# A change to a kernel

A Trainium2 kernel in raw Bass. Each change is traced through the code before it is run; then its result is given, and at the end why.

## The inputs

The reference program's inputs, by name, type and shape:

~~~text
L0_attn_x: float32 [4, 1024, 256]
L0_attn_wq: float32 [256, 256]
L0_attn_bq: float32 [256]
L0_attn_wk: float32 [256, 256]
L0_attn_bk: float32 [256]
L0_attn_wv: float32 [256, 256]
L0_attn_bv: float32 [256]
L0_attn_wo: float32 [256, 256]
L0_attn_bo: float32 [256]
L0_ffn_wqkv: float32 [2, 256, 1536]
L0_ffn_q_scale: float32 [2, 64]
L0_ffn_k_scale: float32 [2, 64]
L0_ffn_wo: float32 [2, 512, 256]
L0_ffn_ln_g: float32 [2, 256]
L0_ffn_ln_b: float32 [2, 256]
L0_ffn_w1: float32 [2, 256, 1364]
L0_ffn_b1: float32 [2, 1364]
L0_ffn_w2: float32 [2, 682, 256]
L0_ffn_b2: float32 [2, 256]
~~~

## The kernel

This version passes the check below. Parts that the changes do not touch are left out, as marked.

~~~python
import concourse.bass as bass
import numpy as np
from concourse import mybir
from contextlib import ExitStack
F32 = mybir.dt.float32
F32R = mybir.dt.float32r
BF16 = mybir.dt.bfloat16
ALU = mybir.AluOpType
ACT = mybir.ActivationFunctionType
AX = mybir.AxisListType
P = 128
B, T, D = 4, 1024, 256
KD = D // P
NT = T // P
CH = 512
NC = T // CH
TC = CH // P
H1, HD1 = 16, 16
HG = 4
NG = H1 // HG
GF = HG * HD1
VW = 32
TERMS = ((0, 0), (0, 1), (0, 2), (1, 0), (1, 1), (2, 0))
STK = len(TERMS) * HD1
DEPTH, H2, HD2, WIN = 2, 8, 64, 128
INNER = H2 * HD2
HID = int(D * 4 * 2 / 3)
QK_SCALE = 8.0
HT = -(-HID // P)
# ... lines 30 to 41 left out
    def __init__(self, sem, per, credit=0):
        self.sem, self.per, self.credit = sem, per, credit
    def of(self, iteration, item):
        return iteration * self.per + (item + 1 + self.credit)
def wait_apart(eng, passed, sem, value):
    eng.wait_ge(sem, value)
    eng.sem_inc(passed, 1)
def prepare(nc, x_all, ident, neg_half, passed, a):
    with ExitStack() as ctx:
        sb = lambda name, shape, dt=F32: ctx.enter_context(nc.sbuf_tensor(name, shape, dt))
        ps = lambda name, shape: ctx.enter_context(nc.psum_tensor(name, shape, F32))
        sem = lambda name: ctx.enter_context(nc.semaphore(name))
# ... lines 54 to 86 left out
        NI = NC * 2 * KD
# ... lines 88 to 91 left out
        mid_ready = Count(sem("mid_ready"), NI, 2)
# ... lines 93 to 140 left out
        def _(dve):
# ... lines 142 to 144 left out
            dve.sem_inc(mid_ready.sem, mid_ready.credit)
# ... lines 146 to 152 left out
            def averages(b):
                wait_apart(dve, passed, counted.sem, counted.of(b, NT - 1))
                for t in range(NT):
                    dve.bn_aggr(mean_var[:, t, :], stats[:, t, :]).then_inc(averaged.sem, 1)
            def take_over(b):
# ... lines 158 to 162 left out
                wait_apart(dve, passed, moved.sem, moved.of(b, 1))
            def normalise(b, t):
                dve.wait_ge(turned_ready.sem, turned_ready.of(b, t - 2))
                dve.tensor_scalar(xn[:, t % 2, :], x_all[:, bass.ds(b * NT + t, 1), :], mean[:, t:t + 1],
                                  rstd[:, t:t + 1], ALU.subtract, ALU.mult).then_inc(xn_ready.sem, 1)
# ... lines 168 to 176 left out
            def mid_low(b, i):
                dve.wait_ge(rest_ready.sem, rest_ready.of(b, i))
                dve.tensor_copy(parts[:, i % 4, 1, :], rest[:, i % 4, :]).then_inc(mid_ready.sem, 1)
                dve.wait_ge(mid_ready.sem, mid_ready.of(b, i))
# ... lines 181 to 210 left out
            dve.tensor_scalar(b_qk[:, 0:KD], b_qk[:, 0:KD], HD1 ** -0.5, None, ALU.mult).then_inc(scaled_bias, 1)
# ... lines 212 to 215 left out
        def _(pool):
            pool.sem_inc(rest_ready.sem, rest_ready.credit)
            def deviations(b):
                pool.wait_ge(averaged.sem, averaged.of(b, NT - 1))
                wait_apart(pool, passed, moved.sem, moved.of(b, -1))
# ... lines 221 to 264 left out
        def _(pe):
# ... lines 266 to 268 left out
            def turn(b, t):
                pe.wait_ge(xn_ready.sem, xn_ready.of(b, t))
                pe.wait_ge(xn_t_ready.sem, xn_t_ready.of(b, t - 2))
                for k in range(KD):
                    mm = pe.transpose(turned[t % 2][:, k * P:(k + 1) * P], xn[:, t % 2, k * P:(k + 1) * P], ident[:, :])
# ... lines 274 to 305 left out
NS = len(SETS)
# ... lines 307 to 309 left out
PIECES = [(qt, k0, min(CH, (qt + 1) * P - k0)) for qt in range(NT) for k0 in range(0, (qt + 1) * P, CH)]
NP = len(PIECES)
# ... lines 312 to 332 left out
def causal_attention(nc, x_all, ident, ident_b, causal_b, passed, a):
    with ExitStack() as ctx:
        sb = lambda name, shape, dt=F32: ctx.enter_context(nc.sbuf_tensor(name, shape, dt))
        ps = lambda name: ctx.enter_context(nc.psum_tensor(name, [P, CH], F32))
        sem = lambda name: ctx.enter_context(nc.semaphore(name))
# ... lines 338 to 346 left out
        inv_sum = sb("inv_sum", [P, NC, TC, HG])
# ... lines 348 to 357 left out
        s_ps = [ps(f"s_ps{i}") for i in range(3)]
        o_ps, ot_ps = ps("o_ps"), ps("ot_ps")
        shift_ps = ot_ps
        def count(name, items, credit=0):
            return Count(sem(name), SLOTS * items, credit)
        st_ready = count("st_ready", NS * HG)
        exp_done = count("exp_done", NS * HG, 8)
        masked = count("masked", len(DIAGONAL))
        pv_done = count("pv_done", NS, 3)
        s_ready = count("s_ready", NP * HG)
# ... lines 368 to 373 left out
        o_copied = count("o_copied", NC, 1)
# ... lines 375 to 465 left out
        def _(pe):
# ... lines 467 to 470 left out
            def score_piece(group, i):
                slot, h, (qt, k0, kw) = group[1], i // NP, PIECES[i % NP]
                pe.wait_ge(piece_done.sem, when(piece_done, group, NP * HG, i - 3))
                last = k0 + kw == (qt + 1) * P
                mm = pe.matmul(s_ps[i % 3][:, 0:kw], q_stack[0:STK, slot, h, qt * P:(qt + 1) * P],
                               k_stack[0:STK, slot, h, k0:k0 + kw], start=True, stop=not last)
                if last:
                    mm = pe.matmul(s_ps[i % 3][:, kw - P:kw], ident_b[:, :], causal_b[:, :], start=False, stop=True)
                mm.then_inc(s_ready.sem, 1)
# ... lines 480 to 483 left out
            def shifted_score(group, i):
# ... lines 485 to 489 left out
                pe.wait_ge(exp_done.sem, when(exp_done, group, NS * HG, i - 3))
# ... lines 491 to 493 left out
            def add_values(group, n):
# ... lines 495 to 497 left out
                pe.wait_ge(exp_done.sem, when(exp_done, group, NS * HG, n * HG + HG - 1))
                if n in DIAGONAL:
                    pe.wait_ge(masked.sem, when(masked, group, len(DIAGONAL), DIAGONAL.index(n)))
                if kt == 0:
                    pe.wait_ge(o_copied.sem, when(o_copied, group, NC, c - 1))
                for h in range(HG):
                    mm = pe.matmul(o_ps[h * VW:(h + 1) * VW, q0:CH], v_sb[:, slot, kt, h * VW:(h + 1) * VW],
                                   probs[:, n % 3, h, q0:CH], start=kt == 0, stop=kt == (c + 1) * TC - 1,
                                   tile_position=(0, h * VW))
                mm.then_inc(pv_done.sem, 1)
            def turn_output(group, c):
                pe.wait_ge(o_copied.sem, when(o_copied, group, NC, c))
                for j in range(TC):
                    mm = pe.transpose(ot_ps[:, j * P:(j + 1) * P], o_sb[:, c, j * P:(j + 1) * P], ident[:, :])
# ... lines 512 to 554 left out
        def _(act):
            for c in (exp_done, o_copied):
# ... lines 557 to 560 left out
            def exponential(group, i):
# ... lines 562 to 566 left out
                act.activation(probs[:, n % 3, h, q0:CH], st_ps[i % 3][:, q0:CH], ACT.Exp).then_inc(exp_done.sem, 1)
            def copy_output(group, c):
                act.wait_ge(pv_done.sem, when(pv_done, group, NS, (NS if c else TC) - 1))
                act.copy(o_sb[:, c, :], o_ps[:, :]).then_inc(o_copied.sem, 1)
            def high_parts(l):
# ... lines 572 to 574 left out
                for i in range(4):
                    cols = slice(i * PIECE, (i + 1) * PIECE)
# ... lines 577 to 596 left out
        def _(dve):
            for c in (piece_done, att_ready):
                dve.sem_inc(c.sem, c.credit)
            def reduce_piece(group, i):
                h, (qt, k0, kw) = i // NP, PIECES[i % NP]
                dve.wait_ge(s_ready.sem, when(s_ready, group, NP * HG, i))
                dve.tensor_reduce(piece_negmax[:, h, i % NP:i % NP + 1], s_ps[i % 3][:, 0:kw], AX.X, ALU.max,
# ... lines 604 to 606 left out
            def join(group, half):
                h = slice(half * HALF, (half + 1) * HALF)
# ... lines 609 to 618 left out
            def normalise(group, c):
                ot = ot_ps[:, :].rearrange("p (t h w) -> p t h w", t=TC, h=HG)
                dve.wait_ge(ot_ready.sem, when(ot_ready, group, NC, c))
                dve.reciprocal(inv_sum[:, c], ot[:, :, :, HD1]).then_inc(summed.sem, 1)
                dve.wait_ge(summed.sem, when(summed, group, NC, c))
                dve.wait_ge(att_stored[c], (group[0] * SLOTS + group[1]) * 16 + 16)
                dve.tensor_tensor(att[:, c], ot[:, :, :, 0:HD1],
                                  inv_sum[:, c].unsqueeze(3).to_broadcast([P, TC, HG, HD1]),
                                  ALU.mult).then_inc(att_ready.sem, 1)
# ... lines 628 to 645 left out
        def _(pool):
# ... lines 647 to 654 left out
            def low_parts(l):
                for i in range(4):
                    cols = slice(i * PIECE, (i + 1) * PIECE)
# ... lines 658 to 660 left out
            def group_work(group, previous, following):
                for n in DIAGONAL:
                    q0 = first_query(*SETS[n])
                    wait_apart(pool, passed, exp_done.sem, when(exp_done, group, NS * HG, n * HG + HG - 1))
# ... lines 665 to 674 left out
def project_causal(nc, x_all, ident, neg_half, passed, a):
    with ExitStack() as ctx:
        sb = lambda name, shape, dt=F32: ctx.enter_context(nc.sbuf_tensor(name, shape, dt))
        ps = lambda name: ctx.enter_context(nc.psum_tensor(name, [P, CH], F32))
        sem = lambda name: ctx.enter_context(nc.semaphore(name))
        count = lambda name, credit=0, per=NT: Count(sem(name), per, credit)
# ... lines 681 to 751 left out
        def _(pe):
# ... lines 753 to 755 left out
            def turn_att(b, t):
                pe.wait_ge(att_in[t % 4], b * (16 * NT // 4) + 16 * (t // 4 + 1))
                pe.wait_ge(att_t_ready.sem, att_t_ready.of(b, t - 2))
                for k in range(KD):
                    mm = pe.transpose(at_ps[t % 2][:, k * P:(k + 1) * P], att[:, t % 4, 2 * k:2 * k + 2, :], ident[:, :])
# ... lines 761 to 768 left out
            def turn_x(b, t):
                pe.wait_ge(xn_ready.sem, xn_ready.of(b, t))
                pe.wait_ge(xt_copied.sem, xt_copied.of(b, t - 2))
                for k in range(KD):
                    mm = pe.transpose(xt_ps[t % 2][:, k * P:(k + 1) * P], xn[:, t % 2, k * P:(k + 1) * P], ident[:, :])
# ... lines 774 to 800 left out
        def _(pool):
            def deviation(b, t):
                wait_apart(pool, passed, averaged.sem, averaged.of(b, t))
# ... lines 804 to 814 left out
        def _(dve):
# ... lines 816 to 826 left out
            def average(b, t):
                wait_apart(dve, passed, counted.sem, counted.of(b, t))
                dve.bn_aggr(mean_var[:, t % 4, :], stats[:, t % 2, :]).then_inc(averaged.sem, 1)
            def normalise(b, t):
                dve.wait_ge(rstd_ready.sem, rstd_ready.of(b, t))
                dve.wait_ge(xt_ready.sem, xt_ready.of(b, t - 2))
                dve.tensor_scalar(xn[:, t % 2, :], x1[:, t % 4, :], mean_var[:, t % 4, 0:1], rstd[:, t % 4:t % 4 + 1],
                                  ALU.subtract, ALU.mult).then_inc(xn_ready.sem, 1)
# ... lines 835 to 839 left out
PAIRS = H2 // 2
PW = 2 * WIN
WPC = CH // WIN
UNITS = NT * PAIRS
GROUPS = UNITS // 2
AHEAD = 3
PARTS = ((0, 0), (0, 1), (1, 0))
GS = 4
EARLY = 2
VR = 6
OUT_AT, NORM_AT = 5 * PAIRS + 1, 6 * PAIRS
LAST = DEPTH * B - 1
def place(u, h):
    q = u % PAIRS
    return q // 2 * 2 + h, q % 2
def layers(nc, ident, neg_half, passed, a):
    with ExitStack() as ctx:
        sb = lambda name, shape, dt=F32: ctx.enter_context(nc.sbuf_tensor(name, shape, dt))
        sem = lambda name: ctx.enter_context(nc.semaphore(name))
        count = lambda name, per, credit=0: Count(sem(name), per, credit)
        qkv_ps = ctx.enter_context(nc.psum_tensor("qkv_ps", [P, 3 * CH], F32))
        turn_ps, s0, s1, pt_ps, o_ps = [ctx.enter_context(nc.psum_tensor(n, [P, CH], F32))
                                        for n in ("turn_ps2", "s2_ps0", "s2_ps1", "pt_ps2", "o_ps2")]
        q_ps, v_ps, s_ps = qkv_ps[:, 0:2 * CH], qkv_ps[:, 2 * CH:3 * CH], (s0, s1)
        ln_ps = (qkv_ps[:, 0:CH], qkv_ps[:, CH:2 * CH])
        pair = ((s0, s1), (pt_ps, o_ps))
# ... lines 866 to 870 left out
        w_down = lambda part, j, m: w_ffn[:, part, DOWN0 + j * D + m * P:DOWN0 + j * D + (m + 1) * P]
        b_up = sb("b_up", [P, 2, HT])
        b_down = sb("b_down", [P, KD])
        ln_g = sb("ln_g", [P, KD])
        ln_b = sb("ln_b", [P, KD])
        head_scale = sb("head_scale", [P, 4, HD2])
        turn_by = sb("turn_by", [P, NT, 4, HD2])
        band = sb("band", [P, PW])
        x_in = sb("x_in", [P, KD, T + 1])
        x_mid = sb("x_mid", [P, KD, T + 1])
        squares = sb("squares", [P, 2 * INNER])
        inv_norm = sb("inv_norm", [P, 2 * H2])
        sum_sq = sb("sum_sq", [P, 2, 2 * H2])
        qn = sb("qn", [P, 2 * INNER])
        rot_c = sb("rot_c", [P, 2 * INNER])
        rot_s = sb("rot_s", [P, 2 * INNER])
        q_t = sb("q_t", [P, 2, PAIRS, P])
        k_t = sb("k_t", [P, PAIRS, T])
# ... lines 889 to 896 stand in the diff
        mean_var = sb("mean_var2", [P, NT, 2])
        var_eps = sb("var_eps2", [P, NT])
        rstd = sb("rstd2", [P, NT])
        hn = sb("hn", [P, TC, D])
        full_t = lambda k: hn[:, :, :].rearrange("p t d -> p (t d)")[:, k * CH:(k + 1) * CH]
        hn_t = sb("hn_t", [P, 2, KD, CH], F32R)
        gate = sb("gate", [P, GS, CH])
        hidden = sb("hidden", [P, 2, HT, CH], F32R)
        fin = sb("fin", [P, TC, D])
        qkv_weights_in = sem("qkv_weights_in")
        ffn_weights_in = sem("ffn_weights_in")
        parts_in = sem("parts_in")
        qkv_go = count("qkv_go", 1)
        tables_go = count("tables_go", 1)
        ffn_go = count("ffn_go", 1)
        x_loaded = sem("x_loaded")
        tables_in = sem("tables_in")
        pads = sem("pads")
        scaled_tables = count("scaled_tables", 1, 1)
        q_ready = count("q_ready", NT)
        v_ready = count("v_ready2", NT, 1)
        squared = count("squared", NT, 1)
        v_copied = count("v_copied2", NT, 1)
        summed = count("summed2", NT)
        clamped = count("clamped", NT, 1)
        inv_ready = count("inv_ready", NT)
        qn_ready = count("qn_ready", NT, 1)
        cos_ready = count("cos_ready", NT, 1)
        sin_ready = count("sin_ready", 4 * NT, 4)
        rot_ready = count("rot_ready", NT, 2)
        turned = count("turned2", 2 * NT, 4)
        turn_copied = count("turn_copied", 2 * NT, 1)
# ... lines 929 to 936 stand in the diff
        o_copied = count("o_copied2", NT, 1)
        wo_ready = count("wo_ready", NC * KD, 4)
        mid_ready = count("mid_ready2", NC * KD, 4)
        ln_ready = count("ln_ready", NC * 2)
        counted = count("counted2", NT)
        averaged = count("averaged2", NT)
        var_ready = count("var_ready2", NC)
        rstd_ready = count("rstd_ready2", NC)
        hn_ready = count("hn_ready", NT)
        back_ready = count("back_ready", NC * KD, 1)
        hn_t_ready = count("hn_t_ready", NC * KD, 1)
        hn_t_split = count("hn_t_split", NC * KD, 1)
        up_ready = count("up_ready", NC * HT)
        gelu_done = count("gelu_done", NC * HT)
        hidden_ready = count("hidden_ready", NC * HT, 2)
        hidden_high = count("hidden_high", NC * HT)
        hidden_split = count("hidden_split", NC * HT, GS)
        down_ready = count("down_ready", NC * KD)
        out_ready = count("out_ready", NC * KD, 2)
# ... lines 956 to 958 left out
        fin_added = count("fin_added", 2 * NC)
# ... lines 960 to 962 left out
        def _(sp):
            def load_qkv_weights(l):
                dmas = [(w_qkv[:, :, :], a["wqkv"][l].rearrange("(k p) n -> p k n", p=P))]
                half = HD2 // 2
                for j, name in ((0, "q_scale"), (2, "k_scale")):
                    dmas += [(head_scale[:, j, :], a[name][l].partition_broadcast(P)),
                             (head_scale[:, j + 1, 0:half], a[name][l, half:HD2].partition_broadcast(P)),
                             (head_scale[:, j + 1, half:HD2], a[name][l, 0:half].partition_broadcast(P))]
# ... lines 971 to 997 left out
            def store_fin(it, c):
                sp.wait_ge(fin_added.sem, fin_added.of(it - B, 2 * c + 1))
# ... lines 1000 to 1015 left out
            for it in range(DEPTH * B):
# ... lines 1017 to 1028 left out
                if it < LAST:
                    sp.wait_ge(rot_ready.sem, rot_ready.of(it, NT - 1))
                    load_tables()
                    sp.wait_ge(mid_ready.sem, mid_ready.of(it, NC * KD - 1))
# ... lines 1033 to 1039 left out
                if it < B:
                    for c in range(NC):
                        for k in range(KD):
                            sp.wait_ge(out_ready.sem, out_ready.of(it, c * KD + k))
# ... lines 1044 to 1056 left out
        def _(pe):
            for c in (v_ready, turned, s_ready, pt_ready, pv_done, wo_ready, back_ready):
                pe.sem_inc(c.sem, c.credit)
            pe.wait_ge(pads, 3)
            def project(it, w, part):
                if w == 0 and part == 0:
                    pe.wait_ge(qkv_go.sem, qkv_go.of(it, 0))
                    pe.wait_ge(hn_t_ready.sem, hn_t_ready.of(it, -1))
                if part < 2:
                    pe.wait_ge(qn_ready.sem, qn_ready.of(it, w - 1))
                else:
                    pe.wait_ge(v_copied.sem, v_copied.of(it, w - 1))
                for k in range(KD):
                    mm = pe.matmul(qkv_ps[:, part * CH:(part + 1) * CH], x_in[:, k, w * P:(w + 1) * P],
                                   w_qkv[:, k, part * INNER:(part + 1) * INNER], start=k == 0, stop=k == KD - 1)
                if part == 1:
                    mm.then_inc(q_ready.sem, 1)
                if part == 2:
                    mm.then_inc(v_ready.sem, 1)
            def final_tiles(it, c, j, bank):
                pe.wait_ge(out_ready.sem, out_ready.of(it, (c + 1) * KD - 1))
                for t in range(2):
                    for k in range(KD):
                        at = k + c * CH + (2 * j + t) * P
                        mm = pe.transpose(bank[:, (t * KD + k) * P:(t * KD + k + 1) * P], x_mid[:, k, at:at + P],
# ... lines 1082 to 1115 stand in the diff
                mm.then_inc(wo_ready.sem, 1)
            def tokens_first(it, c):
                pe.wait_ge(mid_ready.sem, mid_ready.of(it, (c + 1) * KD - 1))
                for t in range(TC):
                    for k in range(KD):
                        mm = pe.transpose(ln_ps[t // 2][:, (t % 2) * D + k * P:(t % 2) * D + (k + 1) * P],
                                          x_mid[:, k, c * CH + t * P:c * CH + (t + 1) * P], ident[:, :])
                    if t % 2:
                        mm.then_inc(ln_ready.sem, 1)
            def features_first(it, c):
                pe.wait_ge(hn_ready.sem, hn_ready.of(it, (c + 1) * TC - 1))
                for k in range(KD):
                    for t in range(TC):
                        mm = pe.transpose(ln_ps[k][:, t * P:(t + 1) * P], hn[:, t, k * P:(k + 1) * P],
                                          ident[:, :])
                    mm.then_inc(back_ready.sem, 1)
            def up(it, c, j):
                i = c * HT + j
                pe.wait_ge(hn_t_split.sem, hn_t_split.of(it, (c + 1) * KD - 1))
                if i == 0:
                    pe.wait_ge(s_masked.sem, s_masked.of(it, 2 * UNITS - 1))
                elif i == 1:
                    pe.wait_ge(pt_copied.sem, pt_copied.of(it, UNITS - 1))
                    pe.wait_ge(o_copied.sem, o_copied.of(it, NT - 1))
                elif i == HT:
                    pe.wait_ge(hidden_ready.sem, hidden_ready.of(it, i - 1))
                elif i == HT + 1:
                    pe.wait_ge(out_ready.sem, out_ready.of(it, KD - 1))
                elif i > 1:
                    pe.wait_ge(hidden_ready.sem, hidden_ready.of(it, i - 2))
                outs = [(0, j, P), (1, HT - 1 + j, P)] if j < HT - 1 else [(0, UT - 1, GL + HL)]
                for bank, tile, rows in outs:
                    steps = [(k, w, h) for k in range(KD) for w, h in PARTS]
                    for n, (k, w, h) in enumerate(steps):
                        mm = pe.matmul(up_pair(c, j)[bank][0:rows, :], w_up(w, k, tile)[:, 0:rows], hn_t[:, h, k, :],
                                       start=n == 0, stop=n == len(steps) - 1)
                mm.then_inc(up_ready.sem, 1)
# ... lines 1153 to 1159 stand in the diff
                    for h in range(2):
                        for kt in range(0 if w else 1, 2):
# ... lines 1162 to 1169 stand in the diff
                        pe.wait_ge(o_copied.sem, o_copied.of(it, w - 1))
                    for h in range(2):
                        for kt in range(0 if w else 1, 2):
                            for u in (2 * g, 2 * g + 1):
                                p, side = place(u, h)
                                head = 2 * p + side
                                mm = pe.matmul(o_ps[side * HD2:(side + 1) * HD2, p * P:(p + 1) * P],
                                               v_sb[:, (w - 1 + kt) % VR, head * HD2:(head + 1) * HD2],
                                               p_t[:, u % 4, h, kt, :], start=kt == (0 if w else 1), stop=kt == 1,
                                               tile_position=(0, side * HD2))
# ... lines 1180 to 1194 stand in the diff
                        project_out(it, 0, u - OUT_AT)
                    if u == NORM_AT:
                        tokens_first(it, 0)
                    if u == NORM_AT + 5:
                        features_first(it, 0)
                    if u == UNITS:
                        up(it, 0, 0)
                    if u >= 4 and u % 2 == 0:
                        values((u - 4) // 2)
            def feed_forward(it, more):
                def down(c, m):
                    pe.wait_ge(hidden_split.sem, hidden_split.of(it, (c + 1) * HT - 2))
                    steps = [(j, w, h) for j in range(HT) for w, h in PARTS]
                    for n, (j, w, h) in enumerate(steps):
                        rows = P if j < HT - 1 else HL
                        if n == (HT - 1) * len(PARTS):
                            pe.wait_ge(hidden_split.sem, hidden_split.of(it, (c + 1) * HT - 1))
                        mm = pe.matmul(pair[c][m][:, :], w_down(w, j, m)[0:rows], hidden[0:rows, h, j, :],
                                       start=n == 0, stop=n == len(steps) - 1)
# ... lines 1214 to 1218 left out
                def turn_next(j):
                    if more:
                        if it >= B and j == 0:
                            pe.wait_ge(fin_added.sem, fin_added.of(it - B, 0))
# ... lines 1223 to 1231 left out
                project_next(0)
                down(0, 1)
                up(it, 1, 0)
                up(it, 1, 1)
                if it >= B:
                    pe.wait_ge(turn_copied.sem, turn_copied.of(it, 2 * NT - 1))
                    final_tiles(it, 0, 0, turn_ps)
                project_next(1)
                turn_next(0)
                up(it, 1, 2)
                turn_next(1)
                up(it, 1, 3)
                up(it, 1, 4)
                if it >= B:
                    if more:
                        pe.wait_ge(turn_copied.sem, turn_copied.of(it + 1, 1))
                    else:
                        pe.wait_ge(fin_added.sem, fin_added.of(it - B, 0))
                    final_tiles(it, 0, 1, turn_ps)
# ... lines 1251 to 1258 stand in the diff
                    for j in range(2):
                        final_tiles(it, 1, j, ln_ps[j])
            for w in range(AHEAD):
                for part in range(3):
                    project(0, w, part)
# ... lines 1264 to 1271 stand in the diff
            attention(LAST)
            feed_forward(LAST, False)
        @block.scalar
        def _(act):
            for c in (squared, v_copied, turn_copied, pt_copied, o_copied, hn_t_ready):
                act.sem_inc(c.sem, c.credit)
            def square(it, w):
                act.wait_ge(q_ready.sem, q_ready.of(it, w))
                act.wait_ge(clamped.sem, clamped.of(it, w - 1))
                act.activation(squares[:, :], q_ps, ACT.Square).then_inc(squared.sem, 1)
            def copy_v(it, w):
                act.wait_ge(v_ready.sem, v_ready.of(it, w))
                if w >= VR:
                    act.wait_ge(pv_done.sem, pv_done.of(it, (w - VR + 2) * PAIRS // 2 - 1))
                act.copy(v_sb[:, w % VR, :], v_ps).then_inc(v_copied.sem, 1)
            def copy_turned(it, w, j):
                act.wait_ge(turned.sem, turned.of(it, 2 * w + j))
                if j == 0:
                    act.wait_ge(s_ready.sem, s_ready.of(it, (w - 1) * PAIRS - 1))
# ... lines 1291 to 1302 stand in the diff
                    for out in (full_t(k), hn_t[:, 0, k, :]):
                        ins = act.activation(out, ln_ps[k], ACT.Identity, bias=ln_b[:, k:k + 1], scale=ln_g[:, k:k + 1])
                    ins.then_inc(hn_t_ready.sem, 1)
            def attention(it):
                def copy_probs(u):
                    k0 = 0 if u // PAIRS else 1
                    act.wait_ge(pt_ready.sem, pt_ready.of(it, u))
                    act.wait_ge(pv_done.sem, pv_done.of(it, u // 2 - 2))
                    act.copy(p_t[:, u % 4, :, k0:2, :],
                             pt_ps[:, :].rearrange("p (h k t) -> p h k t", h=2, k=2)[:, :, k0:2, :])\
                       .then_inc(pt_copied.sem, 1)
                def copy_output(w):
                    act.wait_ge(pv_done.sem, pv_done.of(it, (w + 1) * PAIRS // 2 - 1))
                    if w == 0:
                        act.wait_ge(wo_ready.sem, wo_ready.of(it, -1))
                    act.copy(o_t[:, :, w * P:(w + 1) * P], o_ps[:, :].rearrange("p (h t) -> p h t", h=PAIRS))\
                       .then_inc(o_copied.sem, 1)
                for u in range(UNITS + 3):
                    w, p = u // PAIRS, u % PAIRS
                    if 2 <= u < UNITS + 2:
                        copy_probs(u - 2)
                    if EARLY <= u < UNITS:
# ... lines 1325 to 1331 left out
                    if u >= PAIRS + 2 and (u - 2) % PAIRS == 0:
                        copy_output((u - 2) // PAIRS - 1)
                    if u == NORM_AT + 6:
                        scale_norm(it, 0)
            def feed_forward(it, more):
                def gelu(c, j):
# ... lines 1338 to 1340 left out
                    act.wait_ge(hidden_split.sem, hidden_split.of(it, i - GS))
# ... lines 1342 to 1344 left out
                def high(c, j):
                    rows = P if j < HT - 1 else HL
                    act.wait_ge(hidden_ready.sem, hidden_ready.of(it, c * HT + j))
# ... lines 1348 to 1373 left out
                if more:
                    for u in range(EARLY):
# ... lines 1376 to 1382 left out
            for u in range(EARLY):
# ... lines 1384 to 1390 left out
        def _(pool):
# ... lines 1392 to 1397 left out
            pool.affine_select(out=band[:, 0:WIN], in_=band[:, 0:WIN], compare_op=ALU.is_ge, fill=BIG, base=0,
                               pattern=[[1, WIN]], channel_multiplier=-1).then_inc(pads, 1)
            pool.affine_select(out=band[:, WIN:PW], in_=band[:, WIN:PW], compare_op=ALU.is_ge, fill=BIG, base=0,
                               pattern=[[-1, WIN]], channel_multiplier=1).then_inc(pads, 1)
            def scale_tables(it):
                pool.wait_ge(tables_go.sem, tables_go.of(it, 0))
                for w in range(NT):
                    ins = pool.tensor_tensor(turn_by[:, w], turn_by[:, w], head_scale[:, :, :], ALU.mult)
                ins.then_inc(scaled_tables.sem, 1)
                pool.wait_ge(scaled_tables.sem, scaled_tables.of(it, 0))
            def norms(it, w):
                wait_apart(pool, passed, summed.sem, summed.of(it, w))
# ... lines 1410 to 1413 left out
            def rotate(it, w):
                pool.wait_ge(qn_ready.sem, qn_ready.of(it, w))
                pool.wait_ge(turned.sem, turned.of(it, 2 * w - 1))
                heads = lambda t, j: t[:, j * INNER:(j + 1) * INNER].rearrange("p (h d) -> p h d", h=H2)
                for j in range(2):
                    ins = pool.tensor_tensor(heads(rot_c, j), heads(qn, j), turn_by[:, w, 2 * j, :].unsqueeze(1)
                                             .to_broadcast([P, H2, HD2]), ALU.mult)
                ins.then_inc(cos_ready.sem, 1)
                pool.wait_ge(cos_ready.sem, cos_ready.of(it, w))
                pool.wait_ge(sin_ready.sem, sin_ready.of(it, 4 * w + 3))
                pool.tensor_tensor(rot_c[:, :], rot_c[:, :], rot_s[:, :], ALU.add).then_inc(rot_ready.sem, 1)
            def deviations(it, c):
                t = slice(c * TC, (c + 1) * TC)
                wait_apart(pool, passed, averaged.sem, averaged.of(it, (c + 1) * TC - 1))
# ... lines 1428 to 1445 left out
                if more:
                    first_windows(it + 1)
            def load_ffn_weights(l):
                for part in range(2):
                    pool.dma_start(w_ffn[:, part, :], a["ffn_weights"][l, part]).then_inc(parts_in, 16)
            first_windows(0)
            load_ffn_weights(0)
            for it in range(B - 1):
                attention(it)
                feed_forward(it, True)
            attention(B - 1)
            feed_forward(B - 1, True)
            pool.wait_ge(down_ready.sem, down_ready.of(B - 1, NC * KD - 1))
            load_ffn_weights(1)
            for b in range(B - 1):
                attention(b + B)
                feed_forward(b + B, True)
            attention(LAST)
# ... lines 1464 to 1470 stand in the diff
            def sums(it, w):
                dve.wait_ge(squared.sem, squared.of(it, w))
                dve.wait_ge(clamped.sem, clamped.of(it, w - 1))
                dve.tensor_reduce(sum_sq[:, 0, :], heads(squares[:, :]), AX.X, ALU.add).then_inc(summed.sem, 1)
            def unit_vectors(it, w):
                dve.wait_ge(inv_ready.sem, inv_ready.of(it, w))
                dve.wait_ge(cos_ready.sem, cos_ready.of(it, w - 1))
                dve.wait_ge(sin_ready.sem, sin_ready.of(it, 4 * w - 1))
                dve.tensor_tensor(heads(qn[:, :]), heads(q_ps), inv_norm[:, :].unsqueeze(2)
                                  .to_broadcast([P, 2 * H2, HD2]), ALU.mult).then_inc(qn_ready.sem, 1)
            def times_sin(it, w):
                if w == 0:
                    dve.wait_ge(scaled_tables.sem, scaled_tables.of(it, 0))
                dve.wait_ge(qn_ready.sem, qn_ready.of(it, w))
                dve.wait_ge(rot_ready.sem, rot_ready.of(it, w - 1))
                half = HD2 // 2
                for j in range(2):
                    src = heads(qn[:, j * INNER:(j + 1) * INNER])
                    dst = heads(rot_s[:, j * INNER:(j + 1) * INNER])
                    for to in range(2):
                        o, i = slice(to * half, (to + 1) * half), slice((1 - to) * half, (2 - to) * half)
                        dve.tensor_tensor(dst[:, :, o], src[:, :, i], turn_by[:, w, 2 * j + 1, o].unsqueeze(1)
                                          .to_broadcast([P, H2, half]), ALU.mult).then_inc(sin_ready.sem, 1)
            def mask_scores(it, u):
                k0 = 0 if u // PAIRS else WIN
                for h in range(2):
                    if h == 0:
                        wait_apart(dve, passed, s_ready.sem, s_ready.of(it, u))
                        wait_apart(dve, passed, pt_ready.sem, pt_ready.of(it, u - 4))
                    dve.tensor_tensor_reduce(p_sb[:, u % 4, h, k0:PW], s_ps[u % 2][:, h * PW + k0:(h + 1) * PW],
                                             band[:, k0:PW], 1.0, BIG, ALU.add, ALU.min,
                                             negmax[:, u % 4, h:h + 1]).then_inc(s_masked.sem, 1)
            def residual(it, c, m):
# ... lines 1504 to 1507 left out
                s = slice(m + c * CH, m + (c + 1) * CH)
                dve.tensor_tensor(x_mid[:, m, s], ln_ps[m], x_in[:, m, s], ALU.add).then_inc(mid_ready.sem, 1)
            tile = lambda t: ln_ps[t % TC // 2][:, (t % 2) * D:(t % 2 + 1) * D]
            def statistics(it, c, half):
# ... lines 1512 to 1515 left out
                if half:
                    wait_apart(dve, passed, counted.sem, counted.of(it, (c + 1) * TC - 1))
                    for t in range(c * TC, (c + 1) * TC):
                        dve.bn_aggr(mean_var[:, t, :], stats[:, t, :]).then_inc(averaged.sem, 1)
            def normalise(it, c, half):
                dve.wait_ge(averaged.sem, averaged.of(it, (c + 1) * TC - 1))
                dve.wait_ge(rstd_ready.sem, rstd_ready.of(it, c))
                dve.wait_ge(hn_t_split.sem, hn_t_split.of(it, c * KD - 1))
                for t in range(c * TC + 2 * half, c * TC + 2 * half + 2):
                    dve.tensor_scalar(hn[:, t % TC, :], tile(t), mean_var[:, t, 0:1], rstd[:, t:t + 1],
                                      ALU.subtract, ALU.mult).then_inc(hn_ready.sem, 1)
            def split_norm(it, c):
                for k in range(KD):
                    dve.wait_ge(hn_t_ready.sem, hn_t_ready.of(it, c * KD + k))
                    dve.tensor_tensor(hn_t[:, 1, k, :], full_t(k), as_float(hn_t[:, 0, k, :]), ALU.subtract)\
                       .then_inc(hn_t_split.sem, 1)
            def final_add(it, c, j, bank):
                dve.wait_ge(fin_turned.sem, fin_turned.of(it - B, 2 * c + j))
                dve.wait_ge(x1_in, 16 * ((it - B) * NC + c + 1))
                tiles = fin[:, 2 * j:2 * j + 2, :]
# ... lines 1536 to 1561 stand in the diff
                        times_sin(it, w + 2)
                    if OUT_AT < u <= OUT_AT + KD:
                        residual(it, 0, u - OUT_AT - 1)
                    if u in (NORM_AT + 1, NORM_AT + 2):
                        statistics(it, 0, u - NORM_AT - 1)
                    if u in (NORM_AT + 3, NORM_AT + 4):
                        normalise(it, 0, u - NORM_AT - 3)
                    if u == NORM_AT + 7:
                        split_norm(it, 0)
            def feed_forward(it, more):
                def gated(c, j):
                    rows = P if j < HT - 1 else HL
                    dve.wait_ge(gelu_done.sem, gelu_done.of(it, c * HT + j))
                    slot = gate[0:rows, (c * HT + j) % GS, :]
                    dve.scalar_tensor_tensor(out=slot, in0=up_pair(c, j)[0][0:rows, :], scalar=b_up[0:rows, 0, j:j + 1],
                                             in1=slot, op0=ALU.add, op1=ALU.mult).then_inc(hidden_ready.sem, 1)
                def low(c, j):
                    rows = P if j < HT - 1 else HL
                    dve.wait_ge(hidden_high.sem, hidden_high.of(it, c * HT + j))
                    dve.tensor_tensor(hidden[0:rows, 1, j, :], gate[0:rows, (c * HT + j) % GS, :],
                                      as_float(hidden[0:rows, 0, j, :]), ALU.subtract).then_inc(hidden_split.sem, 1)
                def output(c, m):
                    dve.wait_ge(down_ready.sem, down_ready.of(it, c * KD + m))
                    s = slice(m + c * CH, m + (c + 1) * CH)
                    dve.scalar_tensor_tensor(out=x_mid[:, m, s], in0=pair[c][m][:, :], scalar=b_down[:, m:m + 1],
                                             in1=x_mid[:, m, s], op0=ALU.add, op1=ALU.add).then_inc(out_ready.sem, 1)
# ... lines 1588 to 1607 left out
                for j in range(HT):
# ... lines 1609 to 1611 left out
                    if it >= B and j in (1, 4):
                        final_add(it, 0, j // 4, turn_ps)
# ... lines 1614 to 1629 left out
                if not more:
                    for j in range(2):
                        final_add(it, 1, j, ln_ps[j])
# ... lines 1633 to 1637 left out
            for u in range(EARLY):
# ... lines 1639 to 1644 left out
def build(nc, a):
    with ExitStack() as ctx:
        sb = lambda name, shape, dt=F32: ctx.enter_context(nc.sbuf_tensor(name, shape, dt))
        ident = sb("ident", [P, P])
# ... lines 1649 to 1651 left out
        passed = ctx.enter_context(nc.semaphore("passed"))
        zeroed = ctx.enter_context(nc.semaphore("zeroed"))
        drawn = ctx.enter_context(nc.semaphore("drawn"))
        with nc.Block() as block:
            @block.gpsimd
            def _(pool):
                pool.memset(ident[:, :], 0.0).then_inc(zeroed, 1)
# ... lines 1659 to 1662 left out
                for m in (ident, ident_b):
# ... lines 1664 to 1668 left out
        with nc.sbuf_tensor("x_all", [P, B * NT, D], F32) as x_all:
            prepare(nc, x_all, ident, neg_half, passed, a)
            causal_attention(nc, x_all, ident, ident_b, causal_b, passed, a)
            project_causal(nc, x_all, ident, neg_half, passed, a)
        layers(nc, ident, neg_half, passed, a)
def rotary_tables():
    f = np.float32
    half = np.arange(0, HD2, 2, dtype=f)
    inv_freq = (f(1.0) / f(10000.0) ** (half / f(HD2))).astype(f)
    t = np.arange(T, dtype=f)
    angle = t[:, None] * inv_freq[None, :]
    base = ((half + f(0.4 * HD2)) / f(1.4 * HD2)).astype(f)
    power = ((t - f(T // 2)) / f(WIN // 2)).astype(f)
    scale = base[None, :] ** power[:, None]
    twice = lambda x: np.concatenate([x, x], axis=-1)
    sign = np.where(np.arange(HD2) < HD2 // 2, f(-1), f(1))
# ... lines 1685 to 1709 left out
~~~

## The check

Each version is built for the chip and then run in the instruction-level simulator with its race detector on. The run must end, and the outputs must be finite and agree with the reference within bounds. A version can fail by a data race, a semaphore race, a deadlock, NaN or inf, wrong values, a read of memory that it has not written, or a refusal by the build. The simulator fills memory that was never written with NaN and refuses most reads of bytes that still belong to an earlier tile.

## Change 1, to the kernel above

~~~diff
--- before.py
+++ after.py
@@ -889,8 +889,8 @@
         v_sb = sb("v_tok", [P, VR, INNER])
         p_sb = sb("p_sb", [P, 4, 2, PW])
         negmax = sb("negmax2", [P, 4, 2])
-        total = sb("total", [P, 4, 2])
-        inv_total = sb("inv_total", [P, 4, 2])
+        total = sb("total", [P, 2, PAIRS, 2])
+        inv_total = sb("inv_total", [P, 2, PAIRS, 2])
         p_t = sb("p_t", [P, 4, 2, 2, P])
         o_t = sb("o_t", [P, PAIRS, T])
         stats = sb("stats2", [P, NT, 6])
@@ -929,8 +929,9 @@
         s_ready = count("s_ready2", UNITS, 8)
         s_masked = count("s_masked", 2 * UNITS, 4)
         exp_done = count("exp_done2", 2 * UNITS)
-        inv_sum = count("inv_sum", UNITS)
-        scaled = count("scaled", 2 * UNITS)
+        inv_sum = count("inv_sum", NT, 2)
+        spread = count("spread", NT)
+        o_scaled = count("o_scaled", NT)
         pt_ready = count("pt_ready", UNITS, 4)
         pt_copied = count("pt_copied", UNITS, 1)
         pv_done = count("pv_done2", GROUPS, 2)
@@ -1082,34 +1083,38 @@
                                           ident[:, :])
                 mm.then_inc(fin_turned.sem, 1)
             def turn(it, w, j):
-                if it > B and 1 <= w <= 3 and j == 0:
-                    pe.wait_ge(fin_added.sem, fin_added.of(it - 1 - B, w))
+                if it > B and w == 2 and j == 0:
+                    pe.wait_ge(fin_added.sem, fin_added.of(it - 1 - B, 3))
+                if w >= 3 and j == 0:
+                    pe.wait_ge(o_scaled.sem, o_scaled.of(it, w - 3))
                 pe.wait_ge(rot_ready.sem, rot_ready.of(it, w))
                 pe.wait_ge(turn_copied.sem, turn_copied.of(it, 2 * w + j - 1))
                 for p in range(PAIRS):
                     mm = pe.transpose(turn_ps[:, p * P:(p + 1) * P],
                                       rot_c[:, j * INNER + p * P:j * INNER + (p + 1) * P], ident[:, :])
                 mm.then_inc(turned.sem, 1)
-            def scores(it, u):
-                w = u // PAIRS
+            def scores(it, g):
+                w = 2 * g // PAIRS
                 pe.wait_ge(turn_copied.sem, turn_copied.of(it, 2 * w + 1))
-                pe.wait_ge(s_masked.sem, s_masked.of(it, 2 * u - 3))
-                if u == 0:
+                pe.wait_ge(s_masked.sem, s_masked.of(it, 4 * g - 1))
+                if g == 0:
                     pe.wait_ge(hidden_ready.sem, hidden_ready.of(it, -1))
                 k0 = max(0, w - 1) * P
                 for h in range(2):
-                    p, side = place(u, h)
-                    r = slice(side * HD2, (side + 1) * HD2)
-                    mm = pe.matmul(s_ps[u % 2][:, (h + 1) * PW - ((w + 1) * P - k0):(h + 1) * PW],
-                                   q_t[r, w % 2, p, :], k_t[r, p, k0:(w + 1) * P], start=True, stop=True)
-                mm.then_inc(s_ready.sem, 1)
+                    for u in (2 * g, 2 * g + 1):
+                        p, side = place(u, h)
+                        r = slice(side * HD2, (side + 1) * HD2)
+                        mm = pe.matmul(s_ps[side][:, (h + 1) * PW - ((w + 1) * P - k0):(h + 1) * PW],
+                                       q_t[r, w % 2, p, :], k_t[r, p, k0:(w + 1) * P], start=True, stop=True)
+                        if h:
+                            mm.then_inc(s_ready.sem, 1)
             def project_out(it, c, m):
                 if c == 0 and m == 0:
                     pe.wait_ge(ffn_go.sem, ffn_go.of(it, 0))
                     pe.wait_ge(qn_ready.sem, qn_ready.of(it, NT - 1))
                 if c == 1 and m == 0:
                     pe.wait_ge(hn_t_ready.sem, hn_t_ready.of(it, KD - 1))
-                pe.wait_ge(o_copied.sem, o_copied.of(it, (c + 1) * WPC - 1))
+                pe.wait_ge(o_scaled.sem, o_scaled.of(it, (c + 1) * WPC - 1))
                 for k in range(INNER // P):
                     mm = pe.matmul(ln_ps[m], w_out[:, k, m * P:(m + 1) * P],
                                    o_t[:, k, c * CH:(c + 1) * CH], start=k == 0, stop=k == INNER // P - 1)
@@ -1153,7 +1158,7 @@
             def attention(it):
                 def turn_probs(u):
                     w = u // PAIRS
-                    pe.wait_ge(scaled.sem, scaled.of(it, 2 * u + 1))
+                    pe.wait_ge(exp_done.sem, exp_done.of(it, 2 * u + 1))
                     pe.wait_ge(pt_copied.sem, pt_copied.of(it, u - 1))
                     if u == 0:
                         pe.wait_ge(out_ready.sem, out_ready.of(it, -1))
@@ -1162,8 +1167,19 @@
                             mm = pe.transpose(pt_ps[:, (h * 2 + kt) * P:(h * 2 + kt + 1) * P],
                                               p_sb[:, u % 4, h, kt * P:(kt + 1) * P], ident[:, :])
                     mm.then_inc(pt_ready.sem, 1)
+                def spread_sums(w):
+                    pe.wait_ge(inv_sum.sem, inv_sum.of(it, w))
+                    pe.wait_ge(turn_copied.sem, turn_copied.of(it, 2 * min(w + 2, NT - 1) + 1))
+                    for p in range(PAIRS):
+                        for side in range(2):
+                            mm = pe.matmul(turn_ps[side * HD2:(side + 1) * HD2, p * P:(p + 1) * P],
+                                           inv_total[:, w % 2, p, side:side + 1].to_broadcast([P, HD2]), ident[:, :],
+                                           start=True, stop=True, tile_position=(0, side * HD2))
+                    mm.then_inc(spread.sem, 1)
                 def values(g):
                     w = 2 * g // PAIRS
+                    if it > B and g == 0:
+                        pe.wait_ge(fin_added.sem, fin_added.of(it - 1 - B, 2))
                     pe.wait_ge(pt_copied.sem, pt_copied.of(it, 2 * g + 1))
                     pe.wait_ge(v_copied.sem, v_copied.of(it, w))
                     if 2 * g % PAIRS == 0:
@@ -1180,15 +1196,19 @@
                     mm.then_inc(pv_done.sem, 1)
                 for u in range(UNITS + 3):
                     w, p = u // PAIRS, u % PAIRS
-                    if EARLY <= u < UNITS:
-                        scores(it, u)
+                    if EARLY <= u < UNITS and u % 2 == 0:
+                        scores(it, u // 2)
                     if 2 <= u < UNITS + 2:
                         turn_probs(u - 2)
                     if p < 2 and w + 1 < NT:
                         turn(it, w + 1, p)
-                    if it > B and u in (2, 6):
-                        pe.wait_ge(turn_copied.sem, turn_copied.of(it, 2 * w + 3))
-                        final_tiles(it - 1, 1, w, turn_ps)
+                    if it > B and u == 1:
+                        final_tiles(it - 1, 1, 0, o_ps)
+                    if it > B and u == 2:
+                        pe.wait_ge(turn_copied.sem, turn_copied.of(it, 3))
+                        final_tiles(it - 1, 1, 1, turn_ps)
+                    if u >= PAIRS + 2 and (u - 2) % PAIRS == 0:
+                        spread_sums((u - 2) // PAIRS - 1)
                     if p >= 1 and w + AHEAD < NT:
                         project(it, w + AHEAD, p - 1)
                     if OUT_AT <= u < OUT_AT + KD:
@@ -1251,8 +1271,7 @@
                 up(it, 1, 5)
                 project_next(2)
                 if more:
-                    for u in range(EARLY):
-                        scores(it + 1, u)
+                    scores(it + 1, 0)
                 down(1, 0)
                 down(1, 1)
                 if not more:
@@ -1264,8 +1283,7 @@
                 if w == 0:
                     turn(0, 0, 0)
                     turn(0, 0, 1)
-            for u in range(EARLY):
-                scores(0, u)
+            scores(0, 0)
             for it in range(LAST):
                 attention(it)
                 feed_forward(it, True)
@@ -1291,12 +1309,14 @@
                 dst = q_t[:, w % 2, :, :] if j == 0 else k_t[:, :, w * P:(w + 1) * P]
                 act.copy(dst, turn_ps[:, :].rearrange("p (h t) -> p h t", h=PAIRS)).then_inc(turn_copied.sem, 1)
             def exponentials(it, u):
-                k0 = 0 if u // PAIRS else WIN
+                w, k0 = u // PAIRS, 0 if u // PAIRS else WIN
+                if u % PAIRS == 0:
+                    act.wait_ge(inv_sum.sem, inv_sum.of(it, w - 2))
                 for h in range(2):
                     act.wait_ge(s_masked.sem, s_masked.of(it, 2 * u + h))
                     act.activation(p_sb[:, u % 4, h, k0:PW], p_sb[:, u % 4, h, k0:PW], ACT.Exp, scale=-1.0,
                                    bias=negmax[:, u % 4, h:h + 1],
-                                   accum_out=total[:, u % 4, h:h + 1]).then_inc(exp_done.sem, 1)
+                                   accum_out=total[:, w % 2, place(u, h)[0], place(u, h)[1]:place(u, h)[1] + 1]).then_inc(exp_done.sem, 1)
             def scale_norm(it, c):
                 act.wait_ge(back_ready.sem, back_ready.of(it, (c + 1) * KD - 1))
                 for k in range(KD):
@@ -1464,7 +1484,7 @@
             feed_forward(LAST, False)
         @block.vector
         def _(dve):
-            for c in (qn_ready, sin_ready, s_masked, mid_ready, hn_t_split, hidden_ready, hidden_split, out_ready):
+            for c in (qn_ready, sin_ready, s_masked, inv_sum, mid_ready, hn_t_split, hidden_ready, hidden_split, out_ready):
                 dve.sem_inc(c.sem, c.credit)
             dve.wait_ge(pads, 5)
             heads = lambda t: t.rearrange("p (h d) -> p h d", d=HD2)
@@ -1536,26 +1556,29 @@
                 dve.tensor_tensor(tiles, bank[:, :].rearrange("p (t d) -> p t d", t=2), tiles, ALU.add)\
                    .then_inc(fin_added.sem, 1)
             def attention(it):
-                def invert_sums(u):
-                    dve.wait_ge(exp_done.sem, exp_done.of(it, 2 * u + 1))
-                    dve.reciprocal(inv_total[:, u % 4, :], total[:, u % 4, :]).then_inc(inv_sum.sem, 1)
-                def scale_probs(u):
-                    k0 = 0 if u // PAIRS else WIN
-                    wait_apart(dve, passed, inv_sum.sem, inv_sum.of(it, u))
-                    for h in range(2):
-                        dve.tensor_scalar(p_sb[:, u % 4, h, k0:PW], p_sb[:, u % 4, h, k0:PW],
-                                          inv_total[:, u % 4, h:h + 1], None, ALU.mult).then_inc(scaled.sem, 1)
-                for u in range(UNITS + 1):
+                def invert_sums(w):
+                    dve.wait_ge(exp_done.sem, exp_done.of(it, 2 * (w + 1) * PAIRS - 1))
+                    if w >= 2:
+                        dve.wait_ge(spread.sem, spread.of(it, w - 2))
+                    dve.reciprocal(inv_total[:, w % 2], total[:, w % 2]).then_inc(inv_sum.sem, 1)
+                def scale_output(w):
+                    dve.wait_ge(spread.sem, spread.of(it, w))
+                    dve.wait_ge(o_copied.sem, o_copied.of(it, w))
+                    window = o_t[:, :, w * P:(w + 1) * P]
+                    dve.tensor_tensor(window, turn_ps[:, :].rearrange("p (h t) -> p h t", h=PAIRS), window, ALU.mult)\
+                       .then_inc(o_scaled.sem, 1)
+                for u in range(UNITS + 4):
                     w, p = u // PAIRS, u % PAIRS
                     if p == 3 and w + AHEAD < NT:
                         sums(it, w + AHEAD)
                     if EARLY <= u < UNITS:
                         mask_scores(it, u)
-                    if u:
-                        invert_sums(u - 1)
-                        scale_probs(u - 1)
-                    if it > B and u in (3, 7):
-                        final_add(it - 1, 1, w, turn_ps)
+                    if u >= PAIRS + 1 and (u - 1) % PAIRS == 0:
+                        invert_sums((u - 1) // PAIRS - 1)
+                    if u >= PAIRS + 3 and (u - 3) % PAIRS == 0:
+                        scale_output((u - 3) // PAIRS - 1)
+                    if it > B and u in (1, 3):
+                        final_add(it - 1, 1, u // 2, turn_ps if u // 2 else o_ps)
                     if p == 0 and w + 2 < NT:
                         unit_vectors(it, w + 2)
                     if p == 1 and w + 2 < NT:
~~~

### Trace

1. Hunks in order.
 - `total`, `inv_total` become [P, 2, PAIRS, 2], slotted by `w % 2`.
 - `inv_sum` counts per window with credit 2. `scaled` goes; `spread` and `o_scaled` are new, NT per iteration, credit 0.
 - `turn` has new waits. `scores` takes a group of two units into `s_ps[side]`. `project_out` waits on `o_scaled`.
 - `turn_probs` waits on `exp_done`. `spread_sums` is new in `turn_ps`. `values(0)` waits on `fin_added`.
 - `final_tiles(it-1, 1, 0)` moves to `o_ps` at u=1, and j=1 goes to `turn_ps` at u=2.
 - `exponentials` waits on `inv_sum` and writes its sums into `total` through `place`.
 - DVE gives `inv_sum` its credit, inverts per window, adds `scale_output`, and runs `final_add` at u=1 and 3.

2. `scores`. For g=1 the units are 2 and 3. `place(2,h)` gives side 0 and `place(3,h)` side 1, so `s_ps[side]` equals the `s_ps[u % 2]` that `mask_scores` reads. The wait `s_masked.of(it, 4*g - 1)` names the second half of unit 2g-1, so both banks have been read. For g=15 it is 59, unit 29. Do interleaved row tiles share a bank? Side 0 uses rows 0-63 and s0, side 1 rows 64-127 and s1. The PSUM page of the Trainium skill forbids different row tiles in one bank at once; these have separate banks. Each unit increments `s_ready` once, at h=1, and matmuls complete in order, so h=0 is covered. The q_t reuse wait `(w-1)*PAIRS-1` still counts units in order.

3. `total`. In a window, q=0..3 and h=0,1 give p = q//2*2+h and side q%2: all eight entries, once each. The reciprocal waits for `exp_done` 2(w+1)*4-1, which is 7 for w=0 and 63 for w=7, so nothing unwritten is read. Reuse: `inv_sum.of(it, w-2)` is it*8+w+1. At it=0, w=0 it is 1, met by credit 2. At it=1, w=0 it is 9 = 2+7, so window 6 has been inverted. At w=7 it is window 5. The slot is free each time.

4. `inv_total`. PE reads it in `spread_sums(w)`; DVE rewrites it at w+2 after `spread.of(it, w-2)`. For w=0 and 1 there is no wait, but DVE itself passed `spread` 6 and 7 of the last iteration in `scale_output(6)` and `(7)`. Ordered.

5. `p_sb`. The scaling instructions and their `scaled` and `inv_sum` waits are removed together. `turn_probs` waits for `exp_done` 2u+1, both halves of unit u. `mask_scores(u)` rewrites the slot after `pt_ready` u-4, which also follows the exponential that read `negmax`. No reader is left uncovered.

6. `spread_sums` arithmetic. Stationary is [128, 64], a broadcast of `inv_total[:, w % 2, p, side]`; moving is `ident` [128, 128]. Output row i, column n is inv_total[n, p, side], in partitions side*64.. and columns p*128... `o_ps` has the same layout, copied to `o_t[:, p, w*128+t]`. The product per query and head is the old normalisation moved past the values matmul. A stationary operand with step 0 is an ordinary element step; one bank holds the 512 columns; both column tiles write disjoint quadrants. Each matmul has `start=True` and nothing accumulates across them. `scale_output` has one PSUM input, fp32 SBUF output, on VectorE: legal.

7. `turn_ps`, a bank with several users. `spread_sums(w)` is at u=4w+6: 6, 10, ..., 34. Before it come `turn(w+2, 0)` and `(w+2, 1)` at u=4w+4 and 4w+5; it waits for `turn_copied` 2(w+2)+1. Next, `turn(w+3, 0)` at u=4w+8 waits for `o_scaled` w. The last turn is window 7 at u=24, waiting for `o_scaled` 4.

8. Does `spread_sums(6)` at u=30 overwrite the bank before `scale_output(5)` has read it? Its printed waits are `inv_sum` 6 and `turn_copied` 15; neither names `o_scaled` 5. On DVE, `scale_output(5)` is at u=27 and `invert_sums(6)` at u=29, with `mask_scores(28)` and `(29)` between. The vector queue is strict FIFO, and the VectorE page says the next operation starts only once the pipe empties unless it is not held. More firmly: `mask_scores` output, `scale_output` and the reciprocal finish on one in-order pipe, so the reciprocal's increment follows the earlier read. The same holds for `spread_sums(7)` at u=34: `scale_output(6)` is at u=31, `invert_sums(7)` at u=33. This rests on one engine finishing in order, the thinnest link.

9. `turn(it+1, 0, 0)` in `turn_next(0)` has no `o_scaled` wait. PE has issued `up(it, 1, 0)` first, which needs `hn_t_split` of chunk 1, hence the chunk-1 norm, the residual and `project_out(it, 1, ·)`, which waits for `o_scaled` 7. Closed through the data chain.

10. Removed wait: `turn(it, 1, 0)` used to wait for `fin_added` 1. `final_tiles(it-1, 0, 1, turn_ps)` was read by `final_add` at j=4 of the DVE feed-forward loop. PE then passed `down(1, ·)`, which waits for `hidden_split` 2*HT-1, with HT=6: `low(1, 5)`, after `hidden_high` of the last tile. The exact place of `low` is left out. At u=1, `final_tiles(it-1, 1, 0, o_ps)` waits for `out_ready` 3, though that comes after `turn(it, 1, 0)`. `low(1, 5)` must follow `gated(1, 5)`; the printed loop over j puts the j=4 add before the j=5 work, as far as its visible lines show.

11. `o_ps` at u=1: `out_ready` 3 is `output(1, 1)`, the reader of `pair[1][1]` = `o_ps`. `values(0)` at u=4 waits for `fin_added` 2, which `final_add` j=0 gives. `turn_ps` at u=2 waits for `turn_copied` 3; `turn(it, 2, 0)` at u=4 waits for `fin_added` 3. DVE's u//2 gives 0 and 1 with matching banks.

12. Deadlock. Trip w=0: PE u=6 waits for `inv_sum` 0 from DVE u=5, which needs `exp_done` 7 from ACT u=3. `turn_copied` 5 is needed at PE u=6 before `values(1)`, while ACT's `copy_output(0)` needs `values(1)`; the old `final_tiles` at u=6 had exactly that wait in that place, and left-out ACT lines stand before `copy_output`. DVE u=7 needs `spread` 0 and `o_copied` 0, both from u=6; PE u=8 needs `o_scaled` 0. `project_out(0, 0)` at u=21 needs `o_scaled` 3, from DVE u=19. Last: `invert_sums(7)` at u=33, `spread_sums(7)` at 34, `scale_output(7)` at 35, inside range(36). No cycle. The earlier `final_add` at u=1 waits for PE u=1, which needs ACT and Pool work too, but of DVE only earlier work.

13. `o_t` reuse: `copy_output(0)` waits for `wo_ready` of the last iteration, after scaled reads. Space grows by 64 bytes per partition.

14. Weighing: nothing was followed to a failure. The riskiest access is `spread_sums(6)` and `(7)` over `turn_ps`, closed by `invert_sums` on the in-order vector queue after `scale_output`; second is the dropped wait of step 10, partly on unseen lines. The forecast is a pass.

Verdict before the run: it passes the check (chance of passing: 83 in 100).

### Result

The version passed the check. It also gave the right result on a Trainium2 chip.

## Why change 1 passed

A near version deadlocked:

~~~text
DeadlockException: Deadlock detected!
simulate(): machine quiescent with 23 timeline(s) still parked — deadlock:
  Core 0: DVE waits for PE, PE waits for ACT, ACT waits for DVE.
  Core 0: DVE is stuck at I-25035 (EventSemaphore, just before kernel.py:1520): s_ready2 (Sem204) is 10 and must be >= 11. PE I-12821 (Matmult, kernel.py:1107) would add 1, but comes 9 instructions after I-12810, where PE is stuck; 253 more instructions would add to it.
  Core 0: PE is stuck at I-12810 (Matmult, kernel.py:1093): turn_copied (Sem203) is 3 and must be >= 4. ACT I-20837 (Tenso
~~~

From that version to this one:

~~~diff
--- before.py
+++ after.py
@@ -1485,5 +1485,5 @@
         @block.vector
         def _(dve):
-            for c in (qn_ready, sin_ready, s_masked, mid_ready, hn_t_split, hidden_ready, hidden_split, out_ready):
+            for c in (qn_ready, sin_ready, s_masked, inv_sum, mid_ready, hn_t_split, hidden_ready, hidden_split, out_ready):
                 dve.sem_inc(c.sem, c.credit)
             dve.wait_ge(pads, 5)
~~~

The easiest place to break is the new ACT wait at the head of each window: `act.wait_ge(inv_sum.sem, inv_sum.of(it, w - 2))`. With `count("inv_sum", NT, 2)`, its target is it*8 + w + 1, so window 0 of iteration 0 already asks for 1, before any sums exist to invert. Adding `inv_sum` to DVE's `dve.sem_inc(c.sem, c.credit)` loop gives 2 at the start, and windows 0 and 1 pass. Window 2 asks for 3, the first real inversion.

The near version lacks only that entry. Its `inv_sum` starts at 0, and the first increment is `invert_sums(0)` at DVE's u=5. DVE is stuck earlier, in `mask_scores(0, 2)`: 2 + 1 + 8 = 11, while `s_ready2` is 10, the credit 8 plus units 0 and 1. PE would add the next one, but is stuck in `turn(0, 1, 1)`: 2 + 1 + 1 = 4, while `turn_copied` is 3. ACT owes that copy and "ACT waits for DVE". The message is cut before naming ACT's semaphore; `inv_sum` is likely, as the versions differ in nothing else.

The rule comes from the code: a target that includes a credit counts on some engine posting that credit. Without it the wait needs real increments instead, and here the first of them, `invert_sums(0)`, itself waits for `exp_done` from ACT.

The trace in hindsight. Step 3 decided the case the near run probes: target 1 at window 0, "met by credit 2", with step 1 naming DVE as the giver. Step 12 then ordered the later waits without a cycle, but did not return to the credit. Steps 10 and 12 rest partly on left-out lines, the place of `low` and the ACT lines before `copy_output`; step 9's chain also passes through unprinted lines of `residual`. The passing check settles that these give no deadlock or detected race in the simulator. Step 8's reuse of `turn_ps` rests on VectorE finishing in order; the correct chip result agrees with it, though one right result does not prove that order.

To carry over. When a change adds a counter whose wait target includes a credit, find the instruction that posts the credit, and compute the first wait with the semaphore at its real starting value.
